# A change to a kernel

A Trainium2 kernel in raw Bass. Each change is traced through the code before it is run; then its result is given, and at the end why.

## The inputs

From the reference program:

~~~python
kernel_name = 'mk_cond_resid_d2_seqx_r4_7d1b5f'
~~~

The reference program's inputs, by name, type and shape:

~~~text
x: float32 [32, 256, 256]
fside_BxSxS_0: float32 [32, 256, 256]
itok_B_0_5: int32 [32]
condB_tauraws: float32 [32]
cond_256: float32 [32, 64]
condB_bn2: float32 [32]
cond_1024: float32 [32, 256]
L0_cond_braak_embed: float32 [6, 256]
L1_cond_tau_ctx: float32 []
L1_cond_Wg: float32 [256, 512]
L1_cond_bg: float32 [256]
L1_cond_Wn1: float32 [64, 256]
L1_cond_bn1: float32 [64]
L1_cond_Wsoma: float32 [256, 256]
L1_cond_bsoma: float32 [256]
L1_cond_Wtemp: float32 [256, 256]
L1_cond_btemp: float32 [256]
L1_cond_Wout: float32 [256, 256]
L1_cond_gamma: float32 [256]
L1_cond_beta: float32 [256]
~~~

## The kernel

This version passes the check below. Parts that the changes do not touch are left out, as marked.

~~~python
from contextlib import ExitStack
import concourse.bass as bass
from concourse import mybir
F32 = mybir.dt.float32
F32R = mybir.dt.float32r
I32 = mybir.dt.int32
ALU = mybir.AluOpType
ACT = mybir.ActivationFunctionType
AX_X = mybir.AxisListType.X
P = 128
def build(nc, x_pos, f_pos, x_chn, f_chn, stage, tau, wn2T, bn2, blendT, embed, tau_ctx, wgT, bg, wn1T, bn1, wsT, bs,
          wtT, bt, woT, gamma, beta, out):
    PAIRS, _, NB, ST, D = x_pos.shape
    _, _, CT, _, S = x_chn.shape
    B = PAIRS * NB
# ... lines 16 to 18 left out
    CH = 16
    REP = P // NT
    KT = S // (REP * CH)
    N = NB * S
    CHN = N // CH
    EPS = 1e-5
    HC = CH // 2
    GROUPS = [(j,) for j in range(HC)] + [(j, j + 1) for j in range(HC, CH, 2)]
    NG = len(GROUPS)
    def width(j):
        return max((CH - j + 1) // 2 * 2, HC)
    NPROD = 4
    NADD = CH - 1
    FAR_AFTER = 9
    bias_d = nc.dram_tensor("bias_rows", (PAIRS, NB, S), F32, kind="Internal").ap()
    with ExitStack() as ctx:
        def sb(name, shape, dt=F32):
            return ctx.enter_context(nc.sbuf_tensor(name, shape, dt))
        def sem(name):
            return ctx.enter_context(nc.semaphore(name))
        ident = sb("ident", [P, P])
        zeros = sb("zeros", [P, S])
        WgT = sb("WgT", [P, 2 * CT, D])
        Wn1T = sb("Wn1T", [P, CT, P])
        Wn2T = sb("Wn2T", [P, REP, NT])
        WsT = sb("WsT", [P, CT, D])
        WtT = sb("WtT", [P, CT, D])
        WoT = sb("WoT", [P, CT, D])
        gammaB = sb("gammaB", [P, D])
        betaB = sb("betaB", [P, D])
        bgC = sb("bgC", [P, CT])
        bsC = sb("bsC", [P, CT])
        btC = sb("btC", [P, CT])
# ... lines 52 to 57 left out
        decayX = sb("decayX", [P, S])
# ... lines 59 to 63 left out
        wrep = sb("wrep", [P, D])
        powers = sb("powers", [P, S + 1])
        chunkend = sb("chunkend", [P, P])
        leave = sb("leave", [P, P // CH, NT])
        read = sb("read", [P, KT, S])
        near = sb("near", [P, CH, D], F32R)
# ... lines 70 to 72 left out
        rowF = sb("rowF", [NSTAGE, 1])
        hot = sb("hot", [NSTAGE, B])
        emb = sb("emb", [NSTAGE, S])
        biasR = sb("biasR", [B, S])
        Wgh, Wgl = sb("Wgh", [P, CT, D], F32R), sb("Wgl", [P, CT, D], F32R)
        Wn1h, Wn1l = sb("Wn1h", [P, CT, P], F32R), sb("Wn1l", [P, CT, P], F32R)
        Wsh, Wsl = sb("Wsh", [P, CT, D], F32R), sb("Wsl", [P, CT, D], F32R)
        negHalf = sb("negHalf", [P, NB * ST])
        xn = sb("xn", [P, NB, ST, D])
        kn = sb("kn", [P, NB, ST, D])
        xT = sb("xT", [P, CT, NB, S])
        kT = sb("kT", [P, CT, NB, S])
        bias = sb("bias", [P, NB, S])
        qT = sb("qT", [P, CT, NB, S])
        prob = sb("prob", [P, NB, ST, S])
        probT = sb("probT", [P, ST, NB, S])
        rowmax = sb("rowmax", [P, NB, ST])
        negmax = sb("negmax", [P, NB, ST])
        rowsum = sb("rowsum", [P, NB, ST])
        rowinv = sb("rowinv", [P, NB, ST])
        x2n = sb("x2n", [P, NB, ST, D])
        x2b = sb("x2b", [P, 2, NB, ST, D])
        x2T = sb("x2T", [P, CT, NB, S])
        x2h, x2l = sb("x2h", [P, CT, NB, S], F32R), sb("x2l", [P, CT, NB, S], F32R)
        cxT = sb("cxT", [P, CT, NB, S])
# ... lines 98 to 106 stand in the diff
        prod = sb("prod", [P, NPROD, CT, N])
        farT = sb("farT", [P, CT, N])
        acc = sb("acc", [P, 2, CT, N])
        soma = sb("soma", [P, 2, CT, N])
        thT = sb("thT", [P, CT, N])
        sgT = sb("sgT", [P, CT, N])
        stats = sb("stats", [P, NB * ST, 6])
        both = sb("both", [P, NB * ST, 2])
        dif = sb("dif", [P, NB * ST])
        dif2 = sb("dif2", [P, NB * ST])
        mean = sb("mean", [P, NB * ST])
        varE = sb("varE", [P, NB * ST])
        rstd = sb("rstd", [P, NB * ST])
        cen = sb("cen", [P, NB * ST, D])
        y = sb("y", [P, 2, NB, ST, D])
        wide = prod[:, :, :, :].rearrange("p i t n -> p (i t n)").rearrange("p (j d) -> p j d", d=D)
        assert NPROD * CT * N == CH * D and CH % NPROD == 0
        nearP = [ctx.enter_context(nc.psum_tensor(f"nearP{i}", [P, CT, N], F32)) for i in range(2)]
        work = [ctx.enter_context(nc.psum_tensor(f"work{i}", [P, 2, N], F32)) for i in range(2)]
        w_in = sem("w_in")
        bias_out = sem("bias_out")
        x_in = sem("x_in")
        k_in = sem("k_in")
        xT_in = sem("xT_in")
        kT_in = sem("kT_in")
# ... lines 132 to 138 left out
        c_hot, c_blmax, c_w4 = sem("c_hot"), sem("c_blmax"), sem("c_w4")
        c_biasrow = sem("c_biasrow")
        c_chunkend, c_leave, c_const = sem("c_chunkend"), sem("c_leave"), sem("c_const")
        c_dve = sem("c_dve")
        q_pool = sem("q_pool")
        score_ps = sem("score_ps")
        max_dv, negmax_dv = sem("max_dv"), sem("negmax_dv")
        prob_sb = sem("prob_sb")
        rowinv_dv = sem("rowinv_dv")
        pT_ps, pT_sb = sem("pT_ps"), sem("pT_sb")
        att_ps = sem("att_ps")
        x2_dv = sem("x2_dv")
        x2b_pool = sem("x2b_pool")
        x2T_ps, x2T_sb = sem("x2T_ps"), sem("x2T_sb")
        x2h_sb, x2l_dv = sem("x2h_sb"), sem("x2l_dv")
        cx_dv = sem("cx_dv")
        h1_ps, h1_sb = sem("h1_ps"), sem("h1_sb")
        g_ps, thG_sb, g_dv = sem("g_ps"), sem("thG_sb"), sem("g_dv")
        m_ps, thM_sb, ms_dv = sem("m_ps"), sem("thM_sb"), sem("ms_dv")
        mN_ps, mN_sb = sem("mN_ps"), sem("mN_sb")
        lv_pool = sem("lv_pool")
        gn_ps, gn_sb = sem("gn_ps"), sem("gn_sb")
        st_ps, Hw_dv = sem("st_ps"), sem("Hw_dv")
        far_ps, far_sb = sem("far_ps"), sem("far_sb")
        near_ps, near_dv, near_pool = sem("near_ps"), sem("near_dv"), sem("near_pool")
# ... lines 164 to 170 stand in the diff
        NLOAD = 13 + 2 * REP
        NLATE = 2 + REP
        NZERO = 7
        def need(eng, s, value):
            if not isinstance(value, int) or value > 0:
                eng.wait_ge(s, value)
        def steps(eng, body):
            def peeled(s):
                body(s, s + 2 < PAIRS, s + 1 < PAIRS, 0 <= s < PAIRS, s >= 1, (s + 1) % 2, (s + 1) // 2)
            peeled(-1)
            peeled(0)
            with eng.Fori(0, (PAIRS - 4) // 2) as i:
                body(i * 2 + 1, True, True, True, True, 0, i + 1)
                body(i * 2 + 2, True, True, True, True, 1, i + 1)
            for s in range(PAIRS - 3, PAIRS + 1):
                peeled(s)
        block = ctx.enter_context(nc.Block())
        @block.sync
        def _(sp):
            def load_xT(pair):
                sp.dma_start(xT[:, :, :, :], x_chn[pair]).then_inc(xT_in, 16)
            def load_bias(pair):
                sp.dma_start(bias[:, :, :], bias_d[pair].partition_broadcast(P)).then_inc(bias_in, 16)
            def load_kT(pair):
                sp.dma_start(kT[:, :, :, :], f_chn[pair]).then_inc(kT_in, 16)
# ... lines 196 to 201 left out
            loads = [
# ... lines 203 to 207 left out
                (WtT[:, :, :], wtT.rearrange("(t p) n -> p t n", p=P)),
                (WoT[:, :, :], woT.rearrange("(t p) n -> p t n", p=P)),
                (gammaB[:, :], gamma.partition_broadcast(P)), (betaB[:, :], beta.partition_broadcast(P)),
                (bgC[:, :], bg), (bsC[:, :], bs), (btC[:, :], bt),
            ]
            for dst, src in loads:
                sp.dma_start(dst, src).then_inc(w_in, 16)
# ... lines 215 to 229 left out
            def load_next(s):
# ... lines 231 to 237 left out
                need(sp, x2_dv, (s + 2) * 4)
                load_xn(s + 2)
            def store_last(s, par):
                need(sp, y_dv, s * 4)
# ... lines 242 to 254 left out
        def _(pool):
            pool.memset(ident[:, :], 0.0).then_inc(c_zero, 1)
# ... lines 257 to 260 left out
            pool.memset(read[:, :, :], 0.0).then_inc(c_zero, 1)
            pool.memset(negHalf[:, :], -0.5).then_inc(c_zero, 1)
            pool.wait_ge(c_zero, NZERO)
            pool.affine_select(out=ident[:, :], in_=ident[:, :], compare_op=ALU.not_equal, fill=1.0, base=0,
# ... lines 265 to 267 left out
            pool.affine_select(out=leave[:, :, :], in_=leave[:, :, :], compare_op=ALU.is_ge, fill=0.0, base=0,
                               pattern=[[-CH, P // CH], [0, NT]], channel_multiplier=1).then_inc(c_mask, 1)
            pool.wait_ge(c_mask, 1)
            pool.affine_select(out=leave[:, :, :], in_=leave[:, :, :], compare_op=ALU.is_ge, fill=0.0,
                               base=CH - 1, pattern=[[CH, P // CH], [0, NT]],
# ... lines 273 to 275 left out
            def queries(pair):
# ... lines 277 to 279 left out
                pool.tensor_tensor(qT[:, :, :, :], xT[:, :, :, :],
                                   bias[:, :, :].unsqueeze(1).to_broadcast([P, CT, NB, S]),
                                   ALU.add).then_inc(q_pool, 1)
            queries(0)
            def body(s, n, a, r, z, pa, h):
                pr = 1 - pa
                def add(j):
                    if not r:
                        return
                    need(pool, near_dv, s * CH + j + 1)
                    if j == FAR_AFTER + 1:
                        need(pool, far_pool, s + 1)
                    elif j > 1:
                        need(pool, near_pool, s * NADD + j - 1)
                    d = acc[:, pr].rearrange("p t (c k) -> p t c k", k=CH)[:, :, :, j:CH]
                    src = prod[:, j % NPROD, :, 0:CHN * (CH - j)].rearrange("p t (c k) -> p t c k", k=CH - j)
                    pool.tensor_tensor(d, d, src, ALU.add).then_inc(near_pool, 1)
                    if j == FAR_AFTER:
                        need(pool, far_sb, (s + 1) * 2)
                        need(pool, near_pool, s * NADD + j)
                        pool.tensor_tensor(acc[:, pr], acc[:, pr], farT[:, :, :], ALU.add)\
                            .then_inc(far_pool, 1)
                for j in range(1, 5):
                    add(j)
                if n:
                    queries(s + 2)
                for j in range(5, 8):
                    add(j)
                if z:
                    tail(s)
                for j in range(8, 10):
                    add(j)
                if a:
                    need(pool, x2_dv, (s + 2) * 4)
                    if z:
                        need(pool, y_dv, s * 4)
                    bb = betaB[:, :].unsqueeze(1).to_broadcast([P, NB * ST, D])
                    pool.tensor_tensor(x2b[:, pa].rearrange("p b t d -> p (b t) d"),
                                       x2n[:, :, :, :].rearrange("p b t d -> p (b t) d"), bb,
                                       ALU.add).then_inc(x2b_pool, 1)
                for j in range(10, 12):
                    add(j)
                if a:
                    need(pool, mN_sb, s + 2)
                    if r:
                        need(pool, st_ps, (s + 1) * 4)
                    each = [P, NB * ST, P // CH, NT]
                    pool.tensor_tensor(lv[:, :, :, :], mN[:, :, :].unsqueeze(2).to_broadcast(each),
                                       leave[:, :, :].unsqueeze(1).to_broadcast(each),
                                       ALU.mult).then_inc(lv_pool, 1)
                for j in range(12, CH):
                    add(j)
            def tail(s):
                need(pool, var_dv, s)
                pool.tensor_tensor(rstd[:, :], varE[:, :], negHalf[:, :], ALU.pow).then_inc(rstd_pool, 1)
            steps(pool, body)
        @block.scalar
        def _(act):
            act.wait_ge(w_in, 16 * NLOAD)
            act.activation(alphaC[:, :], tauC[:, :], ACT.Exp).then_inc(c_exp, 1)
            act.activation(alphaX[:, :], tauX[:, :], ACT.Exp).then_inc(c_exp, 1)
            act.wait_ge(c_blmax, 1)
            for t in range(CT):
                act.activation(blT[:, t, :], blT[:, t, :], ACT.Exp, bias=blM[:, t:t + 1],
                               accum_out=blS[:, t:t + 1]).then_inc(c_blexp, 1)
# ... lines 345 to 367 stand in the diff
                        need(act, pT_ps, (s + 1) * 2 + t + 1)
                        act.copy(probT[:, t].rearrange("p b s -> p (b s)"), work[0][:, t, :]).then_inc(pT_sb, 1)
                if r:
                    for t in range(CT):
                        need(act, far_ps, s * 2 + t + 1)
# ... lines 373 to 389 stand in the diff
                                       scale=0.5).then_inc(thG_sb, 1)
                    need(act, m_ps, s + 2)
                    act.activation(thM[:, :], work[0][:, 0, :], ACT.Tanh, bias=bn2C[:, 0:1],
                                   scale=0.5).then_inc(thM_sb, 1)
                    need(act, mN_ps, s + 2)
                    if r:
                        need(act, lv_pool, s + 1)
                    act.activation(mN[:, :, :], work[0][:, 1, :].rearrange("p (q n) -> p q n", n=P)[:, :, 0:NT],
                                   ACT.Copy, bias=2.0).then_inc(mN_sb, 1)
            steps(act, body)
        @block.tensor
        def _(pe):
            pe.wait_ge(c_ident, 1)
            pe.wait_ge(c_hot, 1)
            pe.matmul(work[0][0:B, 0, 0:S], hot[:, :], emb[:, :], start=True, stop=True).then_inc(c_bias_ps, 1)
            pe.wait_ge(c_w4, 1)
            for t in range(CT):
                ins = pe.transpose(work[1][:, 0, t * P:(t + 1) * P],
                                   w4[:, t].rearrange("p r n -> p (r n)"), ident[:, :])
            ins.then_inc(c_wrep_ps, 1)
            pe.wait_ge(c_chunkend, 1)
            pe.transpose(work[1][:, 1, 0:P], chunkend[:, :], ident[:, :]).then_inc(c_leave_ps, 1)
            pe.wait_ge(c_const, 1)
            def transposes(dst, src_of, done):
                for t in range(2):
# ... lines 415 to 422 stand in the diff
                    ins.then_inc(done, 1)
            def thrice(dst, lh, ll, rh, rl, first, last):
                pe.matmul(dst, lh, rh, start=first, stop=False)
                pe.matmul(dst, ll, rh, start=False, stop=False)
                return pe.matmul(dst, lh, rl, start=False, stop=last)
            def flat(v, k):
                return v[:, k].rearrange("p b s -> p (b s)")
            def body(s, n, a, r, z, pa, h):
                pr = 1 - pa
                def near_group(g):
                    if not r:
                        return
# ... lines 435 to 456 stand in the diff
                        ins = pe.matmul(dst[:, m // 2, (m % 2) * D:(m % 2 + 1) * D],
                                        lv[:, b * ST + st, off:off + REP, :].rearrange("p c n -> p (c n)"),
                                        gn[:, b, st, :], start=True, stop=True)
                        if m % 2:
# ... lines 461 to 470 stand in the diff
                                                qT[:, k, b, t * P:(t + 1) * P], kT[:, k, b, :],
                                                start=(k == 0), stop=(k == CT - 1))
                        ins.then_inc(score_ps, 1)
                if r:
                    need(pe, g_dv, (s + 1) * 2)
                    for b in range(NB):
# ... lines 477 to 508 stand in the diff
                    for b in range(NB):
                        for t in range(ST):
                            for k in range(ST):
                                ins = pe.matmul(work[0][:, b, t * D:(t + 1) * D],
# ... lines 513 to 562 stand in the diff
                        if e == 0:
                            need(pe, cx_dv, (s + 2) * 4)
                        for k in range(CT):
# ... lines 566 to 585 stand in the diff
            chain = [0]
            def link(ins):
                chain[0] += 1
                ins.then_inc(c_dve, 1)
                dve.wait_ge(c_dve, chain[0])
            dve.wait_ge(w_in, 16 * NLOAD)
            dve.wait_ge(c_row, 1)
            link(dve.tensor_copy(stF[:, :], stI[:, :]))
            link(dve.tensor_copy(rowF[:, :], rowI[:, :]))
            dve.tensor_scalar(hot[:, :], stF[:, :], rowF[:, 0:1], None, ALU.is_equal).then_inc(c_hot, 1)
            link(dve.tensor_reduce(blM[:, :], blT[:, :, :], AX_X, ALU.max))
            dve.tensor_scalar(blM[:, :], blM[:, :], -1.0, None, ALU.mult).then_inc(c_blmax, 1)
            dve.wait_ge(c_exp, 2)
            for a_ in (alphaC, alphaX):
                link(dve.tensor_scalar(a_[:, :], a_[:, :], 1.0, None, ALU.add))
                link(dve.reciprocal(a_[:, :], a_[:, :]))
            dve.wait_ge(c_zero, NZERO)
            dve.tensor_scalar(decayX[:, :], zeros[:, :], alphaX[:, 0:1], None, ALU.add)
            dve.memset(powers[:, 0:1], 1.0)
            link(dve.tensor_tensor_scan(powers[:, 1:S + 1], alphaC[:, 0:1].to_broadcast([P, S]), zeros[:, :],
                                        1.0, ALU.mult, ALU.add))
            ce = chunkend[:, :].rearrange("p (c k) -> p c k", k=CH)
            for k in range(CH):
                ins = dve.tensor_copy(ce[:, :, k], powers[:, CH - 1 - k:CH - k].to_broadcast([P, P // CH]))
            ins.then_inc(c_chunkend, 1)
            dve.wait_ge(c_blexp, CT)
            link(dve.reciprocal(blR[:, :], blS[:, :]))
            for t in range(CT):
                for r in range(REP):
                    ins = dve.tensor_scalar(w4[:, t, r, :], blT[:, t, :], blR[:, t:t + 1], 0.25,
                                            ALU.mult, ALU.mult)
            ins.then_inc(c_w4, 1)
            for c in range(S // CH - 1):
                kk, m, t0 = c % REP, c // REP, (c + 1) * CH
                dve.tensor_copy(read[kk * NT:(kk + 1) * NT, m, t0:S], powers[kk * NT:(kk + 1) * NT, 1:1 + S - t0])
            dve.wait_ge(c_bias_ps, 1)
            dve.tensor_copy(biasR[:, :], work[0][0:B, 0, 0:S]).then_inc(c_biasrow, 1)
            dve.wait_ge(c_wrep_ps, 1)
            link(dve.tensor_copy(wrep[:, :], work[1][:, 0, 0:D]))
            dve.wait_ge(c_leave_ps, 1)
            dve.tensor_copy(leave[:, :, :],
                            work[1][:, 1, 0:NT].unsqueeze(1).to_broadcast([P, P // CH, NT])).then_inc(c_leave, 1)
            for j in range(CH):
                ins = dve.tensor_scalar(wide[:, j, :], wrep[:, :], powers[:, j:j + 1], None, ALU.mult)
            link(ins)
            link(dve.tensor_copy(near[:, :, :], wide))
            for r in range(1, REP, 2):
                rows = slice(r * NT, (r + 1) * NT)
                dve.tensor_tensor(near[rows], wide[rows], near[rows].bitcast(F32), ALU.subtract)
            for v in (bgC, btC, bn2C):
                dve.tensor_scalar(v[:, :], v[:, :], 0.5, None, ALU.mult)
            link(dve.tensor_scalar(WoT[:, :, :], WoT[:, :, :], 0.5, None, ALU.mult))
            dve.wait_ge(w_late, 16 * NLATE)
            for w, hi, lo in ((WgT[:, 0:CT, :], Wgh, Wgl), (Wn1T[:, :, :], Wn1h, Wn1l), (WsT[:, :, :], Wsh, Wsl)):
                link(dve.tensor_copy(hi[:, :, :], w))
                ins = dve.tensor_tensor(lo[:, :, :], w, hi[:, :, :].bitcast(F32), ALU.subtract)
            ins.then_inc(c_const, 1)
            for par in range(2):
                dve.memset(y[:, par, 0, 0, 0:1], 0.0).then_inc(y_out[par], 16)
            def body(s, n, a, r, z, pa, h):
                def near_group(g):
                    if not r:
                        return
                    need(dve, near_ps, s * NG + g + 1)
                    at = 0
# ... lines 651 to 657 stand in the diff
                        else:
                            need(dve, near_pool, s * NADD + (j - NPROD if j >= NPROD else j - NPROD + 1))
# ... lines 660 to 678 stand in the diff
                        dve.tensor_reduce(rowmax[:, b, :], work[0][:, b, :].rearrange("p (t s) -> p t s", s=S),
                                          AX_X, ALU.max).then_inc(max_dv, 1)
# ... lines 681 to 706 stand in the diff
                    if r:
                        need(dve, x2b_pool, s + 1)
                    for b in range(NB):
                        need(dve, att_ps, (s + 1) * 2 + b + 1)
                        for t in range(ST):
                            dve.scalar_tensor_tensor(
# ... lines 713 to 719 stand in the diff
                        dve.tensor_tensor(x2l[:, k].rearrange("p b s -> p (b s)"), work[0][:, k, :],
                                          x2h[:, k].rearrange("p b s -> p (b s)").bitcast(F32),
                                          ALU.subtract).then_inc(x2l_dv, 1)
# ... lines 723 to 735 stand in the diff
                    dve.tensor_tensor(dif[:, :], stats[:, :, 1], stats[:, :, 4], ALU.subtract)\
                       .then_inc(both_dv, 1)
                    need(dve, both_dv, s * 2)
                    dve.tensor_scalar(mean[:, :], both[:, :, 0], 0.5, None, ALU.mult).then_inc(mean_dv, 1)
                    dve.tensor_tensor(dif2[:, :], dif[:, :], dif[:, :], ALU.mult).then_inc(mean_dv, 1)
                    dve.tensor_scalar(varE[:, :], both[:, :, 1], 1.0 / D, EPS, ALU.mult, ALU.add)\
                       .then_inc(mean_dv, 1)
                    need(dve, mean_dv, s * 3)
# ... lines 744 to 756 stand in the diff
                    need(dve, cen_dv, s * 4)
                    need(dve, y_out[pa], h * 16)
                    for q in range(NB * ST):
# ... lines 760 to 769 stand in the diff
           L1_cond_Wtemp, L1_cond_btemp, L1_cond_Wout, L1_cond_gamma, L1_cond_beta):
    import numpy as np
    import concourse.bacc as bacc
    from concourse.bass_utils import run_bass_kernel_spmd
    def by_partition(v):
        return np.asarray(v).reshape(-1, P).T
    B, S, D = x.shape
    NB = 2
    def by_position(v):
        return np.asarray(v).reshape(B // NB, NB, S // P, P, D).transpose(0, 3, 1, 2, 4)
    def by_channel(v):
        return np.asarray(v).reshape(B // NB, NB, S, D // P, P).transpose(0, 4, 3, 1, 2)
    arrays = {
        "x_pos": by_position(x), "f_pos": by_position(fside_BxSxS_0),
        "x_chn": by_channel(x), "f_chn": by_channel(fside_BxSxS_0), "stage": itok_B_0_5, "tau": condB_tauraws,
        "wn2T": np.asarray(cond_256).T, "bn2": condB_bn2, "blendT": np.asarray(cond_1024).T,
        "embed": L0_cond_braak_embed, "tau_ctx": np.asarray(L1_cond_tau_ctx).reshape(1),
        "wgT": np.asarray(L1_cond_Wg).T, "bg": by_partition(L1_cond_bg), "wn1T": np.asarray(L1_cond_Wn1).T,
        "bn1": L1_cond_bn1, "wsT": np.asarray(L1_cond_Wsoma).T, "bs": by_partition(L1_cond_bsoma),
        "wtT": np.asarray(L1_cond_Wtemp).T, "bt": by_partition(L1_cond_btemp), "woT": np.asarray(L1_cond_Wout).T,
        "gamma": L1_cond_gamma, "beta": L1_cond_beta,
    }
    arrays = {"in_" + k: np.ascontiguousarray(v) for k, v in arrays.items()}
    nc = bacc.Bacc("TRN2", target_bir_lowering=False, num_devices=1)
    args = [nc.dram_tensor(k, v.shape, mybir.dt.from_np(v.dtype), kind="ExternalInput").ap()
# ... lines 795 to 798 left out
    return got.transpose(0, 2, 3, 1, 4).reshape(B, S, D)
~~~

## The check

Each version is built for the chip and then run in the instruction-level simulator with its race detector on. The run must end, and the outputs must be finite and agree with the reference within bounds. A version can fail by a data race, a semaphore race, a deadlock, NaN or inf, wrong values, a read of memory that it has not written, or a refusal by the build. The simulator fills memory that was never written with NaN and refuses most reads of bytes that still belong to an earlier tile. The race detector takes semaphore waits and drains, with what follows from them, as order. Queue order serves between TensorE's matmuls and transposes, except in the row-tile case below; on another engine it does not order a compute instruction's write after an earlier compute instruction's read, whatever the distance. It also counts as data races, when nothing orders them, two engines on one PSUM bank and 32-partition quadrant, reads included; two matmuls from different row tiles of one tiling mode into one bank and quadrant; and two Pool instructions in which different Q7 cores both read or both write the same 16 partitions, the cores being counted from each operand's start partition. A wait on an engine's compute instruction covers its earlier compute instructions. Most reads of SBUF or PSUM bytes last written under another tensor's name are refused, padding included.

## Change 1, to the kernel above

~~~diff
--- before.py
+++ after.py
@@ -98,9 +98,9 @@
         h1 = sb("h1", [P, N])
         thM = sb("thM", [P, N])
         mN = sb("mN", [P, NB * ST, NT])
-        ms = sb("ms", [P, N], F32R)
+        ms = sb("ms", [P, 2, N], F32R)
         thG = sb("thG", [P, CT, N])
-        gT = sb("gT", [P, CT, N])
+        gT = sb("gT", [P, 2, CT, N])
         gn = sb("gn", [P, NB, ST, D])
         lv = sb("lv", [P, NB * ST, P // CH, NT])
         Hw = sb("Hw", [P, NB, KT, D])
@@ -164,7 +164,7 @@
         far_pool = sem("far_pool")
         soma_ps, soma_sb = sem("soma_ps"), sem("soma_sb")
         tg_ps, tg_sb, sg_dv = sem("tg_ps"), sem("tg_sb"), sem("sg_dv")
-        o_ps = sem("o_ps")
+        o_ps, o_sb = sem("o_ps"), sem("o_sb")
         st_dv, both_dv, mean_dv, var_dv = sem("st_dv"), sem("both_dv"), sem("mean_dv"), sem("var_dv")
         rstd_pool = sem("rstd_pool")
         cen_dv, y_dv = sem("cen_dv"), sem("y_dv")
@@ -345,23 +345,26 @@
             act.wait_ge(c_const, 1)
             def body(s, n, a, r, z, pa, h):
                 pr = 1 - pa
+                def exps(b):
+                    need(act, negmax_dv, (s + 1) * 2 + b + 1)
+                    if b == 0 and r:
+                        need(act, rowinv_dv, s + 1)
+                    for t in range(ST):
+                        act.activation(prob[:, b, t, :], work[0][:, b, t * S:(t + 1) * S], ACT.Exp,
+                                       bias=negmax[:, b, t:t + 1],
+                                       accum_out=rowsum[:, b, t:t + 1]).then_inc(prob_sb, 1)
+                if a:
+                    exps(0)
                 if r:
                     for b in range(NB):
                         need(act, gn_ps, s * 2 + b + 1)
                         act.copy(gn[:, b].rearrange("p t d -> p (t d)"), work[1][:, b, :]).then_inc(gn_sb, 1)
                 if a:
-                    for b in range(NB):
-                        need(act, negmax_dv, (s + 1) * 2 + b + 1)
-                        if b == 0 and r:
-                            need(act, rowinv_dv, s + 1)
-                        for t in range(ST):
-                            act.activation(prob[:, b, t, :], work[0][:, b, t * S:(t + 1) * S], ACT.Exp,
-                                           bias=negmax[:, b, t:t + 1],
-                                           accum_out=rowsum[:, b, t:t + 1]).then_inc(prob_sb, 1)
+                    exps(1)
                 if z:
                     for t in range(CT):
                         need(act, tg_ps, (s - 1) * 2 + t + 1)
-                        act.activation(thT[:, t, :], nearP[0][:, t, :], ACT.Tanh, bias=btC[:, t:t + 1],
+                        act.activation(thT[:, t, :], work[1][:, t, :], ACT.Tanh, bias=btC[:, t:t + 1],
                                        scale=0.5).then_inc(tg_sb, 1)
                 if a:
                     for t in range(ST):
@@ -373,17 +376,27 @@
                         if t == 0:
                             need(act, far_pool, s)
                         act.copy(farT[:, t, :], work[1][:, t, :]).then_inc(far_sb, 1)
+                if a:
+                    for t in range(CT):
+                        need(act, x2T_ps, (s + 1) * 2 + t + 1)
+                        act.copy(x2h[:, t].rearrange("p b s -> p (b s)"), work[0][:, t, :]).then_inc(x2h_sb, 1)
+                        act.copy(x2T[:, t].rearrange("p b s -> p (b s)"), work[0][:, t, :]).then_inc(x2T_sb, 1)
+                if r:
                     for t in range(CT):
                         need(act, soma_ps, s * 2 + t + 1)
                         act.activation(soma[:, pr, t, :], work[1][:, t, :], ACT.Gelu,
                                        bias=bsC[:, t:t + 1]).then_inc(soma_sb, 1)
                 if a:
-                    for t in range(CT):
-                        need(act, x2T_ps, (s + 1) * 2 + t + 1)
-                        act.copy(x2h[:, t].rearrange("p b s -> p (b s)"), work[0][:, t, :]).then_inc(x2h_sb, 1)
-                        act.copy(x2T[:, t].rearrange("p b s -> p (b s)"), work[0][:, t, :]).then_inc(x2T_sb, 1)
                     need(act, h1_ps, s + 2)
                     act.activation(h1[:, :], work[0][:, 0, :], ACT.Gelu, bias=bn1C[:, 0:1]).then_inc(h1_sb, 1)
+                if z:
+                    for b in range(NB):
+                        need(act, o_ps, (s - 1) * 2 + b + 1)
+                        if b == 0:
+                            need(act, y_dv, (s - 1) * 4)
+                        act.copy(cen[:, b * ST:(b + 1) * ST, :].rearrange("p t d -> p (t d)"),
+                                 work[1][:, b, :]).then_inc(o_sb, 1)
+                if a:
                     for t in range(CT):
                         need(act, g_ps, (s + 1) * 2 + t + 1)
                         act.activation(thG[:, t, :], work[1][:, t, :], ACT.Tanh, bias=bgC[:, t:t + 1],
@@ -415,8 +428,9 @@
                     for i in range(N // P):
                         ins = pe.transpose(dst[:, t, i * P:(i + 1) * P], src_of(t, i), ident[:, :])
                     ins.then_inc(done, 1)
-            def project(dst, weights, parts, done):
+            def project(dst, weights, parts, done, free):
                 for e in range(CT):
+                    free(e)
                     for k, part in enumerate(parts):
                         ins = pe.matmul(dst[:, e, :], weights[:, k, e * P:(e + 1) * P], part,
                                         start=(k == 0), stop=(k == len(parts) - 1))
@@ -435,22 +449,19 @@
                     p = nearP[g % 2]
                     if g == 0:
                         need(pe, ms_dv, (s + 1) * 2)
-                        if z:
-                            need(pe, tg_sb, s * 2)
-                    elif g == 1:
-                        need(pe, Hw_dv, s * 4 + 2)
-                    else:
-                        need(pe, near_dv, s * CH + GROUPS[g - 2][-1] + 1)
+                    last = GROUPS[g - 2][-1] + 1 if g >= 2 else GROUPS[NG - 2 + g][-1] + 1 - CH
+                    need(pe, near_dv, s * CH + last)
                     for t in range(CT):
                         at = 0
                         for j in GROUPS[g]:
                             k = width(j)
                             ins = pe.matmul(p[:, t, at:at + CHN * k], near[:, j, t * P:(t + 1) * P],
-                                            ms[:, :].rearrange("p (c k) -> p c k", k=CH)[:, :, 0:k],
+                                            ms[:, pr, :].rearrange("p (c k) -> p c k", k=CH)[:, :, 0:k],
                                             start=True, stop=True)
                             at += CHN * k
                     ins.then_inc(near_ps, 1)
-                def states(b, dst):
+                def states(b):
+                    dst = work[1]
                     for m in range(KT):
                         st = m // (KT // ST)
                         off = (m % (KT // ST)) * REP
@@ -461,10 +472,10 @@
                             ins.then_inc(st_ps, 1)
                 if a:
                     need(pe, q_pool, s + 2)
-                    if r:
-                        need(pe, mN_sb, s + 1)
                     need(pe, kT_in, (s + 2) * 16)
                     for b in range(NB):
+                        if r:
+                            need(pe, mN_sb if b else thM_sb, s + 1)
                         for t in range(ST):
                             for k in range(CT):
                                 ins = pe.matmul(work[0][:, b, t * S:(t + 1) * S],
@@ -477,32 +488,27 @@
                         for t in range(ST):
                             for k in range(CT):
                                 ins = pe.transpose(work[1][:, b, t * D + k * P:t * D + (k + 1) * P],
-                                                   gT[:, k, b * S + t * P:b * S + (t + 1) * P], ident[:, :])
+                                                   gT[:, pr, k, b * S + t * P:b * S + (t + 1) * P], ident[:, :])
                         ins.then_inc(gn_ps, 1)
+                near_group(0)
+                near_group(1)
                 if z:
                     need(pe, near_pool, s * NADD)
-                    project(nearP[0], WtT, [acc[:, pa, k, :] for k in range(CT)], tg_ps)
-                if r:
-                    if z:
-                        need(pe, near_dv, s * CH)
-                    need(pe, lv_pool, s + 1)
-                    need(pe, gn_sb, (s + 1) * 2)
-                    states(0, nearP[1])
-                    states(1, work[1])
+                    if not r:
+                        need(pe, o_sb, (s - 1) * 2)
+                    project(work[1], WtT, [acc[:, pa, k, :] for k in range(CT)], tg_ps,
+                            lambda e: r and need(pe, gn_sb, s * 2 + e + 1))
+                near_group(2)
                 if a:
                     need(pe, prob_sb, (s + 2) * 4)
                     transposes(work[0], lambda t, i: prob[:, i // ST, i % ST, t * P:(t + 1) * P], pT_ps)
-                near_group(0)
-                if r:
-                    need(pe, Hw_dv, (s + 1) * 4)
-                    for t in range(CT):
-                        for b in range(NB):
-                            for m in range(KT):
-                                ins = pe.matmul(work[1][:, t, b * S:(b + 1) * S],
-                                                Hw[:, b, m, t * P:(t + 1) * P], read[:, m, :],
-                                                start=(m == 0), stop=(m == KT - 1))
-                        ins.then_inc(far_ps, 1)
-                near_group(1)
+                if r:
+                    need(pe, lv_pool, s + 1)
+                    if z:
+                        need(pe, tg_sb, s * 2)
+                    need(pe, gn_sb, (s + 1) * 2)
+                    states(0)
+                near_group(3)
                 if a:
                     need(pe, pT_sb, (s + 2) * 2)
                     need(pe, k_in, (s + 2) * 16)
@@ -513,50 +519,59 @@
                                                 probT[:, k, b, t * P:(t + 1) * P], kn[:, b, k, :],
                                                 start=(k == 0), stop=(k == ST - 1))
                         ins.then_inc(att_ps, 1)
-                near_group(2)
-                if r:
-                    need(pe, far_sb, (s + 1) * 2)
+                if r:
+                    need(pe, Hw_dv, s * 4 + 2)
+                    states(1)
+                near_group(4)
+                if r:
+                    need(pe, Hw_dv, (s + 1) * 4)
+                    for t in range(CT):
+                        for b in range(NB):
+                            for m in range(KT):
+                                ins = pe.matmul(work[1][:, t, b * S:(b + 1) * S],
+                                                Hw[:, b, m, t * P:(t + 1) * P], read[:, m, :],
+                                                start=(m == 0), stop=(m == KT - 1))
+                        ins.then_inc(far_ps, 1)
+                        near_group(5 + t)
+                if a:
+                    need(pe, x2_dv, (s + 2) * 4)
+                    transposes(work[0], lambda t, i: x2n[:, i // ST, i % ST, t * P:(t + 1) * P], x2T_ps)
+                if r:
                     for e in range(CT):
+                        need(pe, far_sb, s * 2 + e + 1)
                         cols = slice(e * P, (e + 1) * P)
                         for k in range(CT):
                             ins = thrice(work[1][:, e, :], Wsh[:, k, cols], Wsl[:, k, cols], flat(x2h, k),
                                          flat(x2l, k), k == 0, k == CT - 1)
                         ins.then_inc(soma_ps, 1)
-                near_group(3)
-                if a:
-                    need(pe, x2_dv, (s + 2) * 4)
-                    transposes(work[0], lambda t, i: x2n[:, i // ST, i % ST, t * P:(t + 1) * P], x2T_ps)
-                near_group(4)
+                near_group(7)
+                if a:
+                    need(pe, x2T_sb, (s + 2) * 2)
+                    need(pe, x2l_dv, (s + 2) * 2)
+                    for k in range(CT):
+                        ins = thrice(work[0][:, 0, :], Wn1h[:, k, :], Wn1l[:, k, :], flat(x2h, k),
+                                     flat(x2l, k), k == 0, k == CT - 1)
+                    ins.then_inc(h1_ps, 1)
                 if z:
                     need(pe, sg_dv, s * 2)
-                    if r:
-                        need(pe, soma_sb, (s + 1) * 2)
-                    else:
-                        need(pe, cen_dv, (s - 1) * 4)
                     for b in range(NB):
+                        if r:
+                            need(pe, soma_sb, s * 2 + b + 1)
                         for t in range(ST):
                             for k in range(CT):
                                 ins = pe.matmul(work[1][:, b, t * D:(t + 1) * D],
                                                 sgT[:, k, b * S + t * P:b * S + (t + 1) * P], WoT[:, k, :],
                                                 start=(k == 0), stop=(k == CT - 1))
                         ins.then_inc(o_ps, 1)
-                near_group(5)
-                if a:
-                    need(pe, x2T_sb, (s + 2) * 2)
-                    need(pe, x2l_dv, (s + 2) * 2)
-                    for k in range(CT):
-                        ins = thrice(work[0][:, 0, :], Wn1h[:, k, :], Wn1l[:, k, :], flat(x2h, k),
-                                     flat(x2l, k), k == 0, k == CT - 1)
-                    ins.then_inc(h1_ps, 1)
-                near_group(6)
-                if a:
-                    if z:
-                        need(pe, cen_dv, s * 4)
-                    elif r:
+                near_group(8)
+                if a:
+                    if r and not z:
                         need(pe, soma_sb, (s + 1) * 2)
                 for e in range(CT):
                     if a:
                         cols = slice(e * P, (e + 1) * P)
+                        if z:
+                            need(pe, o_sb, (s - 1) * 2 + e + 1)
                         for k in range(CT):
                             thrice(work[1][:, e, :], Wgh[:, k, cols], Wgl[:, k, cols], flat(x2h, k),
                                    flat(x2l, k), k == 0, False)
@@ -566,20 +581,18 @@
                             ins = pe.matmul(work[1][:, e, :], WgT[:, CT + k, cols], flat(cxT, k),
                                             start=False, stop=(k == CT - 1))
                         ins.then_inc(g_ps, 1)
-                    near_group(7 + e)
+                    near_group(9 + e)
                 if a:
                     need(pe, h1_sb, s + 2)
                     pe.matmul(work[0][:, 0, :], Wn2T[:, :, :].rearrange("p r n -> p (r n)"), h1[:, :],
                               start=True, stop=True).then_inc(m_ps, 1)
-                near_group(9)
+                near_group(11)
                 if a:
                     need(pe, thM_sb, s + 2)
                     for i in range(N // P):
                         ins = pe.transpose(work[0][:, 1, i * P:(i + 1) * P], thM[:, i * P:(i + 1) * P],
                                            ident[:, :])
                     ins.then_inc(mN_ps, 1)
-                near_group(10)
-                near_group(11)
             steps(pe, body)
         @block.vector
         def _(dve):
@@ -651,7 +664,7 @@
                     for j in GROUPS[g]:
                         n, m = width(j), CH - j
                         src = nearP[g % 2][:, :, at:at + CHN * n].rearrange("p t (c k) -> p t c k", k=n)
-                        gv = gT[:, :, :].rearrange("p t (c k) -> p t c k", k=CH)
+                        gv = gT[:, 1 - pa].rearrange("p t (c k) -> p t c k", k=CH)
                         dst = prod[:, j % NPROD, :, 0:CHN * m].rearrange("p t (c k) -> p t c k", k=m)
                         if j == 0:
                             dst = acc[:, 1 - pa].rearrange("p t (c k) -> p t c k", k=CH)
@@ -660,19 +673,20 @@
                         dve.tensor_tensor(dst, src[:, :, :, 0:m], gv[:, :, :, 0:m], ALU.mult)\
                            .then_inc(near_dv, 1)
                         at += CHN * n
-                if r:
-                    need(dve, thM_sb, s + 1)
-                    dve.tensor_scalar(ms[:, :], thM[:, :], 2.0, None, ALU.add).then_inc(ms_dv, 1)
-                    need(dve, ms_dv, s * 2 + 1)
-                    up = slice(P // 2, P)
-                    dve.scalar_tensor_tensor(out=ms[up, :], in0=thM[up, :], scalar=2.0,
-                                             in1=ms[up, :].bitcast(F32), op0=ALU.add, op1=ALU.subtract)\
-                       .then_inc(ms_dv, 1)
-                    for t in range(CT):
-                        need(dve, thG_sb, s * 2 + t + 1)
-                        dve.scalar_tensor_tensor(out=gT[:, t, :], in0=thG[:, t, :], scalar=1.0,
-                                                 in1=x2T[:, t].rearrange("p b s -> p (b s)"),
-                                                 op0=ALU.add, op1=ALU.mult).then_inc(g_dv, 1)
+                def gate(t):
+                    need(dve, thG_sb, (s + 1) * 2 + t + 1)
+                    if t == 0 and r:
+                        need(dve, gn_ps, s * 2)
+                    dve.scalar_tensor_tensor(out=gT[:, pa, t, :], in0=thG[:, t, :], scalar=1.0,
+                                             in1=x2T[:, t].rearrange("p b s -> p (b s)"),
+                                             op0=ALU.add, op1=ALU.mult).then_inc(g_dv, 1)
+                def weigh_states(b):
+                    for k in range(2):
+                        need(dve, st_ps, s * 4 + 2 * b + k + 1)
+                        dve.tensor_tensor(
+                            Hw[:, b, 2 * k:2 * k + 2, :],
+                            work[1][:, k, :].rearrange("p (m d) -> p m d", d=D),
+                            wrep[:, :].unsqueeze(1).to_broadcast([P, 2, D]), ALU.mult).then_inc(Hw_dv, 1)
                 if a:
                     for b in range(NB):
                         need(dve, score_ps, (s + 1) * 2 + b + 1)
@@ -681,26 +695,24 @@
                         need(dve, max_dv, (s + 1) * 2 + b + 1)
                         dve.tensor_scalar(negmax[:, b, :], rowmax[:, b, :], -1.0, None, ALU.mult)\
                            .then_inc(negmax_dv, 1)
+                near_group(0)
+                near_group(1)
                 if z:
                     for t in range(CT):
                         need(dve, tg_sb, (s - 1) * 2 + t + 1)
                         dve.scalar_tensor_tensor(out=sgT[:, t, :], in0=thT[:, t, :], scalar=1.0,
                                                  in1=soma[:, pa, t, :], op0=ALU.add, op1=ALU.mult)\
                            .then_inc(sg_dv, 1)
-                if r:
-                    for b in range(NB):
-                        for k in range(2):
-                            need(dve, st_ps, s * 4 + 2 * b + k + 1)
-                            dve.tensor_tensor(
-                                Hw[:, b, 2 * k:2 * k + 2, :],
-                                (work[1] if b else nearP[1])[:, k, :].rearrange("p (m d) -> p m d", d=D),
-                                wrep[:, :].unsqueeze(1).to_broadcast([P, 2, D]), ALU.mult).then_inc(Hw_dv, 1)
-                near_group(0)
+                near_group(2)
+                if r:
+                    weigh_states(0)
                 if a:
                     need(dve, prob_sb, (s + 2) * 4)
                     dve.reciprocal(rowinv[:, :, :], rowsum[:, :, :]).then_inc(rowinv_dv, 1)
-                near_group(1)
-                near_group(2)
+                near_group(3)
+                if r:
+                    weigh_states(1)
+                near_group(4)
                 if a:
                     need(dve, rowinv_dv, s + 2)
                     need(dve, x_in, (s + 2) * 16)
@@ -713,7 +725,7 @@
                                 out=x2n[:, b, t, :], in0=work[0][:, b, t * D:(t + 1) * D],
                                 scalar=rowinv[:, b, t:t + 1], in1=xn[:, b, t, :],
                                 op0=ALU.mult, op1=ALU.add).then_inc(x2_dv, 1)
-                near_group(3)
+                near_group(5)
                 if a:
                     for k in range(CT):
                         need(dve, x2T_sb, (s + 1) * 2 + k + 1)
@@ -723,13 +735,14 @@
                         for b in range(NB):
                             dve.tensor_tensor_scan(cxT[:, k, b, :], decayX[:, :], x2T[:, k, b, :], 0.0,
                                                    ALU.mult, ALU.add).then_inc(cx_dv, 1)
-                near_group(4)
+                near_group(6)
+                near_group(7)
                 if z:
                     for q in range(NB * ST):
                         b, t = q // ST, q % ST
                         if t == 0:
-                            need(dve, o_ps, (s - 1) * 2 + b + 1)
-                        dve.bn_stats(stats[:, q, :], work[1][:, b, t * D:(t + 1) * D]).then_inc(st_dv, 1)
+                            need(dve, o_sb, (s - 1) * 2 + b + 1)
+                        dve.bn_stats(stats[:, q, :], cen[:, q, :]).then_inc(st_dv, 1)
                     need(dve, st_dv, s * 4)
                     dve.tensor_tensor(both[:, :, :], stats[:, :, 1:3], stats[:, :, 4:6], ALU.add)\
                        .then_inc(both_dv, 1)
@@ -744,13 +757,13 @@
                     dve.scalar_tensor_tensor(out=varE[:, :], in0=dif2[:, :], scalar=0.25, in1=varE[:, :],
                                              op0=ALU.mult, op1=ALU.add).then_inc(var_dv, 1)
                     for q in range(NB * ST):
-                        b, t = q // ST, q % ST
                         dve.scalar_tensor_tensor(
-                            out=cen[:, q, :], in0=work[1][:, b, t * D:(t + 1) * D], scalar=mean[:, q:q + 1],
+                            out=cen[:, q, :], in0=cen[:, q, :], scalar=mean[:, q:q + 1],
                             in1=gammaB[:, :], op0=ALU.subtract, op1=ALU.mult).then_inc(cen_dv, 1)
-                near_group(5)
-                near_group(6)
-                near_group(7)
+                near_group(8)
+                near_group(9)
+                if a:
+                    gate(0)
                 if z:
                     need(dve, rstd_pool, s)
                     need(dve, x2b_pool, s)
@@ -760,10 +773,18 @@
                         dve.scalar_tensor_tensor(
                             out=y[:, pa, q // ST, q % ST, :], in0=cen[:, q, :], scalar=rstd[:, q:q + 1],
                             in1=x2b[:, pa, q // ST, q % ST, :], op0=ALU.mult, op1=ALU.add).then_inc(y_dv, 1)
-                near_group(8)
-                near_group(9)
                 near_group(10)
+                if a:
+                    gate(1)
                 near_group(11)
+                if a:
+                    need(dve, thM_sb, s + 2)
+                    dve.tensor_scalar(ms[:, pa, :], thM[:, :], 2.0, None, ALU.add).then_inc(ms_dv, 1)
+                    need(dve, ms_dv, (s + 1) * 2 + 1)
+                    up = slice(P // 2, P)
+                    dve.scalar_tensor_tensor(out=ms[up, pa, :], in0=thM[up, :], scalar=2.0,
+                                             in1=ms[up, pa, :].bitcast(F32), op0=ALU.add, op1=ALU.subtract)\
+                       .then_inc(ms_dv, 1)
             steps(dve, body)
 def kernel(x, fside_BxSxS_0, itok_B_0_5, condB_tauraws, cond_256, condB_bn2, cond_1024, L0_cond_braak_embed,
            L1_cond_tau_ctx, L1_cond_Wg, L1_cond_bg, L1_cond_Wn1, L1_cond_bn1, L1_cond_Wsoma, L1_cond_bsoma,
~~~

### Trace

1. The diff in order, no judgement.
 - SBUF: `ms` becomes `[P, 2, N]`, `gT` becomes `[P, 2, CT, N]`.
 - Semaphore `o_sb` is added.
 - ACT: `exps(0)` moves before the gn copies, `exps(1)` after; thT reads `work[1]`; the x2h/x2T copies move before the soma activation; o copies `work[1]` to `cen` with `o_sb`.
 - PE: `project` gains `free`; near groups get a new `last` rule and read `ms[:, pr]`; `states(b)` always targets `work[1]`; score waits are split over thM_sb/mN_sb; gn reads `gT[:, pr]`; tg goes to `work[1]`; states, far, x2T transposes, soma, h1, o and g are reordered.
 - DVE: `gate` and the ms computation move to the end of iteration s for pair s+1; `weigh_states` reads `work[1]`; bn_stats and the centring read `cen`.

2. Shapes and space. The printed slices give S = D = 256, NB = CT = ST = 2, N = 512, KT = 4, REP = 4, NT = 32. Growth is 2048 B for ms and 4096 B for gT. Printed large tensors: constants through Wsl 52,740 B; xn, kn, xT, kT, bias, qT, prob, probT 30,720; x2n, x2b, x2T, x2h, x2l, cxT 28,672; h1, thM, mN, ms, thG, gT 20,992; gn, lv, Hw 16,384; prod, farT, acc, soma, thT, sgT 45,056; cen and y 12,288. Together they make 206,852 B. The w4 and blT uses add about 1,280 B, and small vectors roughly 1 KiB with padding. That is below the limit of about 212,800 B, but some declarations are left out. No overflow is shown. PSUM stays at 4 + 4 banks.

3. Do the two halves of ms and gT match? At s=-1, pa=0 writes half 0 for pair 0; at s=0, pr=0 reads it. At s=1, pa=0 and pr=1. In the loop body s=1 has pa=0 and s=2 has pa=1, which agrees. ms_dv reaches 2 after s=-1, and PE at s=0 needs `(s + 1) * 2` = 2. The inner wait is 1, then 3. These counts close.

4. Can gate overwrite gT still being read? At s, half pa held pair s-1. PE transposes are covered by `need(dve, gn_ps, s * 2)`. DVE's own near reads of pair s-1 need more than queue order: PE group 1 waits near_dv s*16+0, and DVE `near_group(1)` waits on that group's near_ps. It closes. The ms write follows DVE `near_group(11)`, whose near_ps wait comes after all reads of pair s-1.

5. nearP reuse. GROUPS has 12 entries. For g=0, last = 14-16 = -2; for g=1, last = 16-16 = 0; for g=2, last = 1. At s=1 the waits are 14, 16 and 17: exactly the readers of the same nearP tensor. No other writer of nearP remains.

6. work[1] in PE order at a middle s.
 - gn waits `g_dv` (s+1)*2, behind both thG reads.
 - tg(e) waits gn_sb s*2+e+1; at s=PAIRS it waits o_sb instead.
 - states(0) waits tg_sb s*2, gn_sb and lv_pool s+1.
 - states(1) waits Hw_dv s*4+2, and far waits Hw_dv (s+1)*4.
 - soma(e) waits far_sb s*2+e+1, o(b) waits soma_sb s*2+b+1, and g(e) waits o_sb (s-1)*2+e+1.
 Each reader of the bank has finished. The skill's PSUM page makes two engines on one bank and quadrant a collision; none is found here.

7. Could the new order deadlock? Pool's tail needs var_dv s, and DVE gives it before group 8, which needs only adds 4 and 5. Pool's x2b needs y_dv s*4, and DVE gives it before group 10, after groups needing adds up to 7. Groups 10 and 11 need adds 8 to 11; 8 and 9 precede x2b, 10 and 11 follow it. gate(0) needs g(0), which needs no y of this iteration. PE group 11 needs near_dv 12, given by DVE group 9. No cycle appears.

8. cen: ACT writes it after y_dv (s-1)*4; DVE reads it after o_sb; the in-place centring comes behind `need(dve, st_dv, s * 4)`. Each buffer handover is ordered.

9. Now the moved x2T block, with x2h and x2l still single: `x2h, x2l = sb("x2h", [P, CT, NB, S], F32R), ...`. Pair s is put there in iteration s-1. In iteration s, PE's soma reads it for pair s: `thrice(work[1][:, e, :], Wsh[:, k, cols], Wsl[:, k, cols], flat(x2h, k), flat(x2l, k), ...)`. Before the change, PE issued soma before the x2T transposes, and ACT waited `soma_ps` before copying x2h. Does anything replace that order?

10. Run s=0 (a and r true). PE waits x2_dv 8, transposes x2n of pair 1 into work[0], and reaches x2T_ps 3 and 4. Only then does it wait `far_sb` 1 and issue soma(0), which reads x2h of pair 0.
 ACT copies farT (far_sb 1, 2), waits x2T_ps 3, and runs `act.copy(x2h[:, t]..., work[0][:, t, :])`, writing pair 1. Its wait on soma_ps comes afterwards.
 PE's soma waits only on farT copies, which precede the x2h copy in ACT's queue. ACT's copy waits only on transposes, which precede soma on PE. Neither side orders the other.

11. Can another wait close it? The x2T_sb wait in PE stands after soma, so it orders neither direction. DVE's x2l write waits x2T_sb (s+1)*2+k+1, with x2T_ps and no soma_ps shown before it, so x2l has the same exposure. A middle trip s=2 repeats it: soma waits far_sb 5 and 6, the copy waits x2T_ps 7 and 8. At s=PAIRS-1, a is false and the conflict disappears. Besides the race, if ACT wins, soma for pair s is computed from pair s+1.

12. Weighing. The halves of ms and gT, the work[1] chain and slot progress all close. The unordered write of x2h against soma's read exists on every schedule from s=0 on, and x2l repeats it. Wrong values depend on timing, whereas the detector works from waits. The forecast is a data race on x2h in SBUF between ACT and TensorE.

Verdict before the run: it fails with a data race (chance of passing: 3 in 100).

### Result

The version failed with a data race.

~~~text
RaceCondition: Single-core race (core 0)
WRITE(x2h) without proper synchronization with prior op READ(x2h) which is PE instruction #149, but this WRITE is only synchronized with PE instructions through #137.
Prior Instruction I-1269 :  PE Matmult out=[dt.float32@work1_set+512:[[1024, 128], [1, 512]]] in=[dt.float32r@x2h_set:[[1024, 128], [1, 512]], dt.float32r@Wsl_set+128:[[512, 128], [1, 128]]] start_tensor_calc=False stop_tensor_calc=False tile_size=(128, 128) tile_position=(0, 0) 
Current Instruction I-786 : ACT TensorCopy wait:S[x2T_ps]>=3 out=[dt.float32r@x2h_set:[[1024, 128], [1, 512]]] in=[dt.float32@work0_set:[[1024, 128], [1, 512]]]  update:S[x2h_sb]++1
~~~

## Trying a fix

Steps 9 to 11 found this. `x2T_ps` >= 3 is `s=0`, `t=0`: ACT's copy I-786, ordered through PE #137. The read, PE #149, is soma's `e=1`, `k=0` matmul with `Wsl_set+128` into `work1_set+512`. A `soma_ps` wait before the copies is missing.

~~~diff
--- before.py
+++ after.py
@@ -379,4 +379,6 @@
                 if a:
                     for t in range(CT):
+                        if t == 0 and r:
+                            need(act, soma_ps, (s + 1) * 2)
                         need(act, x2T_ps, (s + 1) * 2 + t + 1)
                         act.copy(x2h[:, t].rearrange("p b s -> p (b s)"), work[0][:, t, :]).then_inc(x2h_sb, 1)
~~~

Both soma projections now finish before `x2h` is overwritten; DVE's `x2l` write follows through `x2T_sb`. The new wait adds no cycle: soma needs `x2_dv`, near groups up to 6 and the `far_sb` increments, all given without this copy, and `h1` comes later on PE. The count is 2 at `s=0` and no space is added. The remaining risk is a second fault hidden by the first, perhaps in left-out lines. Chance of passing: 88 in 100.

The patched version passed the check.

The run confirms that the added wait ends the race in the simulator; it was not run on a chip. The patch cures the fault. Waiting for both projections is no excess, since each reads both `k` slices of `x2h`. It gives up the overlap of soma with ACT's copies and with the work that waits for them, such as DVE's `x2l` write. PE's transposes stay ahead of soma; moving them behind it would be another place to mend.

## Why change 1 failed

The rule comes from the check's text and the message: a write after another engine's read needs a wait that covers the read. Before the change two things protected these lines: PE issued soma ahead of the `x2T_ps` transposes, and ACT waited for `soma_ps` before it copied.

A chip is exposed too: the Trainium skill's architecture overview says engines synchronize only through semaphores and calls unsynced access a real hazard. Soma could take values of the next pair; that was not run.

The trace in hindsight. Steps 9 to 11 decided it and hold.

Recounted and right: the 206,852 B sum in step 2, the waits 14, 16 and 17 in step 5, `x2_dv` 8 in step 10, and `x2T_ps` 7 and 8 at s = 2 in step 11.

The space total in step 2 rested on partly left-out declarations; the simulator run shows that the build accepted it. The pass of the patched version supports steps 3 to 8 in the simulator. The second exposure, on `x2l`, has no message of its own; in the patched version `x2T_sb` comes behind the new wait and removes it.

A second half for both `x2h` and `x2l` would be no easy repair: it adds 8,192 B to step 2's sum, which gives 215,044 B and exceeds the limit of about 212,800 B.

To carry over. When a producer's block is moved ahead of the last reader of a single-buffered tensor, recheck that a wait of the writer, direct or through a chain of waits, still covers that reader: the semaphore it waits for is still incremented after the reader, or it still waits for the reader's own semaphore.
